# A change to a kernel

A Trainium2 kernel in Tile for eight cores. Each change is traced through the code before it is run; then its result is given, and at the end why.

## The inputs

From the reference program:

~~~python
kernel_name = 'mk_seq_postln_d1_jaxref_r8_26aad3'
_drawn_inputs = setup_float32
def setup_float32(seed: int=0):
    np.random.seed(seed)
    _w = jnp.asarray
    def _L0_attn_setup():
        import jax, jax.numpy as jnp
        import numpy as np
        import math
        NUM_HEADS = 8
        D_HEAD = 128
        DEPTH = 1
        LAMBDA_INIT = 0.8 - 0.6 * math.exp(-0.3 * DEPTH)
        EPS = 1e-05
        key = jax.random.key(0)
        ks = jax.random.split(key, 10)
        B, N, D = (2, 256, 128)
        s = 0.02
        return {'X': jax.random.normal(ks[0], (B, N, D), jnp.float32), 'Wq': jax.random.normal(ks[1], (2 * D_HEAD * NUM_HEADS, D), jnp.float32) * s, 'Wk': jax.random.normal(ks[2], (2 * D_HEAD * NUM_HEADS, D), jnp.float32) * s, 'Wv': jax.random.normal(ks[3], (2 * D_HEAD * NUM_HEADS, D), jnp.float32) * s, 'Wo': jax.random.normal(ks[4], (D, 2 * D_HEAD * NUM_HEADS), jnp.float32) * s, 'lambda_q1': jax.random.normal(ks[5], (NUM_HEADS, D_HEAD), jnp.float32) * 0.1, 'lambda_k1': jax.random.normal(ks[6], (NUM_HEADS, D_HEAD), jnp.float32) * 0.1, 'lambda_q2': jax.random.normal(ks[7], (NUM_HEADS, D_HEAD), jnp.float32) * 0.1, 'lambda_k2': jax.random.normal(ks[8], (NUM_HEADS, D_HEAD), jnp.float32) * 0.1, 'rms_scale': jnp.ones((2 * D_HEAD,), jnp.float32)}
    _L0_attn_in = _L0_attn_setup()
    def _L0_ffn_setup():
        import jax, jax.numpy as jnp
        import numpy as np
        NUM_EXPERTS = 8
        EXPERT_CAPACITY = 2.0
        key = jax.random.key(0)
        k1, k2, k3, k4 = jax.random.split(key, 4)
        B, T, C, H, E = (4, 512, 128, 512, NUM_EXPERTS)
        x = jax.random.normal(k1, (B, T, C), jnp.float32)
        gate_w = jax.random.normal(k2, (C, E), jnp.float32) * 0.02
        w1 = jax.random.normal(k3, (E, C, H), jnp.float32) * 0.02
        w2 = jax.random.normal(k4, (E, H, C), jnp.float32) * 0.02
        return {'x': x, 'gate_w': gate_w, 'w1': w1, 'w2': w2}
    _L0_ffn_in = _L0_ffn_setup()
    _d = {'L0_attn_X': _L0_attn_in['X'], 'L0_attn_Wq': _L0_attn_in['Wq'], 'L0_attn_Wk': _L0_attn_in['Wk'], 'L0_attn_Wv': _L0_attn_in['Wv'], 'L0_attn_Wo': _L0_attn_in['Wo'], 'L0_attn_lambda_q1': _L0_attn_in['lambda_q1'], 'L0_attn_lambda_k1': _L0_attn_in['lambda_k1'], 'L0_attn_lambda_q2': _L0_attn_in['lambda_q2'], 'L0_attn_lambda_k2': _L0_attn_in['lambda_k2'], 'L0_attn_rms_scale': _L0_attn_in['rms_scale'], 'L0_ffn_gate_w': _L0_ffn_in['gate_w'], 'L0_ffn_w1': _L0_ffn_in['w1'], 'L0_ffn_w2': _L0_ffn_in['w2']}
    _x0 = _d['L0_attn_X']
    _d['L0_attn_X'] = jax.random.normal(jax.random.fold_in(jax.random.key(0), 1), (2, 1024, 128), dtype=_x0.dtype)
    del _x0
    return _d
def setup_float32(seed=0):
    import zlib
    import numpy as np
    out = dict(_drawn_inputs(seed))
    spreads = {'L0_attn_rms_scale': (1.0, 0.2)}
    factors = {'L0_attn_lambda_k2': 3.025, 'L0_ffn_gate_w': 5.373, 'L0_ffn_w1': 4.805, 'L0_ffn_w2': 4.739}
    for name, (base, spread) in spreads.items():
        noise = np.random.default_rng([zlib.crc32(name.encode()), seed]).standard_normal(out[name].shape)
        drawn = base * np.exp(spread * noise) if base else spread * noise
        out[name] = jnp.asarray(drawn.astype(out[name].dtype))
    for name, factor in factors.items():
        out[name] = (out[name] * factor).astype(out[name].dtype)
    return out
def setup_inputs():
    return {k: jnp.asarray(v).astype(jnp.bfloat16) for k, v in setup_float32(0).items()}
~~~

## The kernel

This version passes the check below. Lines that stand in the diff are not repeated here, as marked.

~~~python
import math
import concourse.bass as bass
from concourse import mybir
from concourse.masks import make_identity
F32 = mybir.dt.float32
F16 = mybir.dt.float16
BF = mybir.dt.bfloat16
ALU = mybir.AluOpType
ACTF = mybir.ActivationFunctionType
ENG = mybir.EngineType
LAMBDA_INIT = 0.8 - 0.6 * math.exp(-0.3)
SCALE = 1.0 / math.sqrt(128.0)
EPS = 1e-5
GROUP = [list(range(8))]
ROUNDS = 4
CAND = 32
WAYS = CAND + 1
def input_shard_spec():
# ... lines 19 to 24 stand in the diff
    with tc.sbuf_pool(name="cst", bufs=1) as cst, tc.sbuf_pool(name="work", bufs=3) as work:
        wqo = cst.tile([128, 2, 128], BF, name="wqo")
        wko = cst.tile([128, 2, 128], BF, name="wko")
        wvo = cst.tile([128, 2, 128], BF, name="wvo")
# ... lines 29 to 35 stand in the diff
        gw = cst.tile([128, 8], BF, name="gw")
        gs = cst.tile([128, 2], BF, name="gs")
# ... lines 38 to 131 stand in the diff
                for j in range(2):
# ... lines 133 to 154 stand in the diff
                )
                dl = cst.tile([8, 8], F32, name="dl")
# ... lines 157 to 170 stand in the diff
            def qk(i):
# ... lines 172 to 196 stand in the diff
                for j in range(2):
                    t1 = work.tile([128, 128], F32, tag="t1", name="t1")
                    nc.vector.tensor_scalar(t1[:], us[:, j, 0, 0:128], rs[:, j, 0:1], None, op0=ALU.mult)
                    nc.vector.scalar_tensor_tensor(
                        out=P[:, j], in0=us[:, j, 1, 0:128], scalar=rs[:, j, 1:2], in1=t1[:], op0=ALU.mult, op1=ALU.add
                    )
                PP[h] = [P]
            def post_t(h):
                P = PP[h][0]
                tp = misc([128, 2, 128], F16, tag="mA", name="tp")
                for j in range(2):
                    nc.tensor.transpose(tp[:, j], P[:, j], idh[:, 0:128])
                PT = work.tile([128, 2, 128], F16, tag="PT", name="PT")
                nc.vector.tensor_copy(PT[:], tp[:])
                PP[h].append(PT)
            def post_gn(h):
                P, PT = PP[h]
                ss = work.tile([128, 2], F32, tag="ss", name="ss")
# ... lines 215 to 221 stand in the diff
                    nc.vector.tensor_tensor_reduce(
                        out=junk[:], in0=gns[j][:, 0:128], in1=P[:, j], scale=1.0 / 256, scalar=EPS,
# ... lines 224 to 234 stand in the diff
                        op0=ALU.mult, op1=ALU.add,
# ... lines 236 to 385 stand in the diff
                    for k in range(2):
                        nc.tensor.matmul(
# ... lines 388 to 419 stand in the diff
                )
        with tc.collective(replica_groups=GROUP, shared_outs=[allo[:]], sems=1) as cc:
            (recv,) = cc.sems
            cc.remote_dma_broadcast_einops(
                allo[:], fin[:].rearrange("p j d -> p (j d)"), remote_sem=recv, repeat="R p f -> S p R f"
# ... lines 425 to 429 stand in the diff
~~~

## The check

Each version is built for the chip and then run in the instruction-level simulator with its race detector on. The run must end, and the outputs must be finite and agree with the reference within bounds. A version can fail by a data race, a semaphore race, a deadlock, NaN or inf, wrong values, a read of memory that it has not written, or a refusal by the build. The simulator fills memory that was never written with NaN and refuses most reads of bytes that still belong to an earlier tile. Tile gives a tile its slot at its first write; tiles of one tag take their slots in the order in which the code first writes them, while other ready work may be reordered; a deadlock over slots is found when the kernel is built. The race detector takes semaphore waits and drains, with what follows from them, as order. Queue order serves between TensorE's matmuls and transposes, except in the row-tile case below; on another engine it does not order a compute instruction's write after an earlier compute instruction's read, whatever the distance. It also counts as data races, when nothing orders them, two engines on one PSUM bank and 32-partition quadrant, reads included; two matmuls from different row tiles of one tiling mode into one bank and quadrant; and two Pool instructions in which different Q7 cores both read or both write the same 16 partitions, the cores being counted from each operand's start partition. A wait on an engine's compute instruction covers its earlier compute instructions. Most reads of SBUF or PSUM bytes last written under another tensor's name are refused, padding included.

## Change 1, to the kernel above

~~~diff
--- before.py
+++ after.py
@@ -19,6 +19,9 @@
     return {"L0_attn_X": ("core_a", None, None)}
 def kernel(tc, ins, outs):
     nc = tc.nc
+    with tc.manual_schedule(engines={ENG.PE, ENG.Activation, ENG.DVE, ENG.Pool}):
+        kernel_body(tc, nc, ins, outs)
+def kernel_body(tc, nc, ins, outs):
     X = ins["L0_attn_X"]
     out = outs[0]
     pid = nc.partition_id()
@@ -29,7 +32,6 @@
         woo = cst.tile([128, 128, 2], BF, name="woo")
         wq0 = cst.tile([128, 2, 128], BF, name="wq0")
         wk0 = cst.tile([128, 2, 128], BF, name="wk0")
-        xo = cst.tile([128, 2, 128], BF, name="xo")
         xk = cst.tile([128, 8, 128], BF, name="xk")
         w1 = cst.tile([128, 8, 512], BF, name="w1")
         w2 = cst.tile([128, 8, 4, 128], BF, name="w2")
@@ -38,94 +40,122 @@
         lam4 = cst.tile([8, 4, 128], BF, name="lam4")
         Wq, Wk, Wv, Wo = (ins["L0_attn_W" + c] for c in "qkvo")
         hrow = bass.ds(pid * 256, 256)
-        nc.sync.dma_start(out=wq0[:], in_=Wq[0:256, :].rearrange("(m p) d -> p m d", m=2))
-        nc.scalar.dma_start(out=wk0[:], in_=Wk[0:256, :].rearrange("(m p) d -> p m d", m=2))
-        nc.gpsimd.dma_start(out=xo[:], in_=X[0, bass.ds((pid % 4) * 256, 256), :].rearrange("(p j) d -> p j d", j=2))
+        pairs = "(p j) d -> p j d"
+        nc.sync.dma_start(out=wq0[:], in_=Wq[0:256, :].rearrange(pairs, j=2))
+        nc.scalar.dma_start(out=wk0[:], in_=Wk[0:256, :].rearrange(pairs, j=2))
         nc.scalar.dma_start(out=xk[:], in_=X[0].rearrange("(p t) d -> p t d", t=8))
-        nc.sync.dma_start(out=wqo[:], in_=Wq[hrow, :].rearrange("(m p) d -> p m d", m=2))
-        nc.sync.dma_start(out=wko[:], in_=Wk[hrow, :].rearrange("(m p) d -> p m d", m=2))
-        nc.scalar.dma_start(out=wvo[:], in_=Wv[hrow, :].rearrange("(p j) d -> p j d", j=2))
-        nc.gpsimd.dma_start(out=woo[:], in_=Wo[:, hrow].rearrange("d (p j) -> d p j", j=2))
+        nc.sync.dma_start(out=wqo[:], in_=Wq[hrow, :].rearrange(pairs, j=2))
+        nc.scalar.dma_start(out=wko[:], in_=Wk[hrow, :].rearrange(pairs, j=2))
+        nc.sync.dma_start(out=woo[:], in_=Wo[:, hrow].rearrange("d (p j) -> d p j", j=2))
+        nc.scalar.dma_start(out=wvo[:], in_=Wv[hrow, :].rearrange(pairs, j=2))
+        nc.sync.dma_start(out=gw[:], in_=ins["L0_ffn_gate_w"][:, :])
         nc.sync.dma_start(out=gs[:], in_=ins["L0_attn_rms_scale"].rearrange("(p j) -> p j", j=2))
-        nc.sync.dma_start(out=gw[:], in_=ins["L0_ffn_gate_w"][:, :])
         for i, n in enumerate(("lambda_q1", "lambda_k1", "lambda_q2", "lambda_k2")):
             nc.sync.dma_start(out=lam4[:, i], in_=ins["L0_attn_" + n][:, :])
         nc.scalar.preload_act_table_set("natural_log_exp_and_others")
         idf = cst.tile([128, 128], F32, name="idf")
         idb = cst.tile([128, 128], BF, name="idb")
         idh = cst.tile([128, 136], F16, name="idh")
+        warm = cst.tile([128, 512], BF, name="warm")
         onesf = cst.tile([128, 128], F32, name="onesf")
+        onesb = cst.tile([128, 128], BF, name="onesb")
         onesh = cst.tile([128, 128], F16, name="onesh")
         mhalf = cst.tile([128, 2], F32, name="mhalf")
         epst = cst.tile([128, 1], F32, name="epst")
-        make_identity(nc, idf[:])
-        nc.vector.tensor_copy(idb[:], idf[:])
-        nc.vector.tensor_copy(idh[:, 0:128], idf[:])
+        xk1 = cst.tile([128, 8, 130], BF, name="xk1")
+        nc.vector.memset(warm[:], 0.0)
+        make_identity(nc, idb[:])
+        nc.vector.memset(onesb[:], 1.0)
         nc.vector.memset(onesf[:], 1.0)
         nc.vector.memset(onesh[:], 1.0)
         nc.vector.memset(mhalf[:], -0.5)
         nc.vector.memset(epst[:], EPS)
+        nc.vector.memset(xk1[:, :, 128:130], 1.0)
         ci = cst.tile([128, CAND], mybir.dt.int32, name="ci")
         nc.gpsimd.iota(ci[:], [[1, CAND]], base=1, channel_multiplier=0)
         cio = cst.tile([128, ROUNDS, CAND], F32, name="cio")
         for r in range(ROUNDS):
             nc.gpsimd.tensor_scalar(cio[:, r], ci[:], float(WAYS) ** -(r + 1), None, op0=ALU.mult)
-        xk1 = cst.tile([128, 8, 130], BF, name="xk1")
-        nc.gpsimd.memset(xk1[:, :, 128:130], 1.0)
-        nc.gpsimd.tensor_copy(xk1[:, :, 0:128], xk[:])
+        nc.vector.tensor_copy(idf[:], idb[:])
+        nc.vector.tensor_copy(idh[:, 0:128], idb[:])
+        nc.gpsimd.tensor_copy(xk1[:, 0:4, 0:128], xk[:, 0:4])
+        nc.gpsimd.tensor_copy(xk1[:, 4:8, 0:128], xk[:, 4:8])
         xT = cst.tile([128, 8, 128], BF, name="xT")
-        xoT = cst.tile([128, 256], BF, name="xoT")
-        xoTf = cst.tile([128, 256], F32, name="xoTf")
         M0 = cst.tile([128, 256], F16, name="M0")
-        own = cst.tile([128, 520], F16, name="own")
-        allw = cst.tile([128, 8, 520], F16, name="allw")
+        ownM = cst.tile([128, 256], F16, name="ownM")
+        ownG = cst.tile([128, 264], F16, name="ownG")
+        allM = cst.tile([128, 8, 256], F16, name="allM")
+        allG = cst.tile([128, 8, 264], F16, name="allG")
         QT = cst.tile([128, 8, 512], F16, name="QT")
         nlam = cst.tile([128, 8], F32, name="nlam")
         acc = cst.tile([128, 2, 136], F32, name="acc")
         gsf = cst.tile([128, 2], F32, name="gsf")
-        gwf = cst.tile([128, 8], F32, name="gwf")
         gwc = cst.tile([128, 8], F32, name="gwc")
+        gwl = cst.tile([128, 8], F16, name="gwl")
         woT = cst.tile([128, 2, 136], F16, name="woT")
+        own_t = bass.ds((pid % 4) * 2, 2)
+        x1 = cst.tile([128, 2, 128], F32, name="x1")
+        x1b = cst.tile([128, 2, 128], BF, name="x1b")
+        x1T = cst.tile([128, 256], BF, name="x1T")
+        p = cst.tile([128, 2, 8], F32, name="p")
+        pall = cst.tile([128, 8, 16], F32, name="pall")
+        pown = cst.tile([128, 8, 2], F32, name="pown")
+        tall = cst.tile([128, 8, 2], F32, name="tall")
+        wm = cst.tile([128, 2, 8], F32, name="wm")
+        z = cst.tile([128, 2, 128], F32, name="z")
+        fin = cst.tile([128, 2, 128], BF, name="fin")
+        allo = cst.tile([128, 8, 256], BF, name="allo")
         with tc.psum_pool(name="pS", bufs=3) as pS, tc.psum_pool(name="pU", bufs=3) as pU, tc.psum_pool(
             name="pM", bufs=1
-        ) as pM, tc.manual_schedule(engines={ENG.PE, ENG.Activation}):
+        ) as pM:
             def misc(shape, dt, tag="mA", name="misc"):
                 return pM.tile(shape, dt, tag=tag, name=name)
+            def heat(n, tag):
+                t = misc([128, 512], F32, tag=tag, name="heat")
+                for _ in range(n):
+                    nc.tensor.matmul(t[:], lhsT=warm[:, 0:128], rhs=warm[:], start=True, stop=True)
+            def maps(t, wq, wk):
+                for j in range(2):
+                    for m in range(2):
+                        nc.tensor.matmul(
+                            t[:, m], lhsT=wq[m * 64 : m * 64 + 64, j], rhs=wk[m * 64 : m * 64 + 64, j],
+                            start=(j == 0 and m == 0), stop=(j == 1 and m == 1), skip_group_check=True,
+                        )
+            heat(6, "mB")
             t = misc([128, 2, 128], F32, name="pm0")
-            for m in range(2):
-                nc.tensor.matmul(t[:, m], lhsT=wq0[:, m], rhs=wk0[:, m], start=True, stop=True)
+            maps(t, wq0, wk0)
             nc.vector.tensor_copy(M0[:], t[:].rearrange("p m d -> p (m d)"))
-            t = misc([128, 2, 128], BF, tag="mB", name="pxo")
-            for j in range(2):
-                nc.tensor.transpose(t[:, j], xo[:, j], idb[:])
-            nc.vector.tensor_copy(xoT[:], t[:].rearrange("p j q -> p (j q)"))
             def emit_q(h, src):
-                t = misc([128, 512], F32, tag="mB", name="pq")
+                t = pS.tile([128, 512], F32, tag="S", name="pq")
                 for m in range(2):
                     nc.tensor.matmul(
-                        t[:, m * 256 : m * 256 + 256], lhsT=src[:, m * 128 : m * 128 + 128], rhs=xoT[:],
-                        start=True, stop=True,
-                    )
-                nc.vector.tensor_copy(QT[:, h], t[:])
+                        t[:, m * 256 : m * 256 + 256].rearrange("p (j q) -> p j q", j=2),
+                        lhsT=src[:, m * 128 : m * 128 + 128], rhs=xT[:, own_t], start=True, stop=True,
+                    )
+                if h == 0:
+                    nc.scalar.copy(QT[:, h, 0:256], t[:, 0:256])
+                    nc.vector.tensor_copy(QT[:, h, 256:512], t[:, 256:512])
+                else:
+                    nc.vector.tensor_copy(QT[:, h], t[:])
             t = pS.tile([128, 8, 128], BF, tag="S", name="pxk")
             for j in range(8):
                 nc.tensor.transpose(t[:, j], xk[:, j], idb[:])
             nc.scalar.copy(xT[:, 0:4], t[:, 0:4])
-            nc.scalar.copy(xT[:, 4:8], t[:, 4:8])
+            nc.vector.tensor_copy(xT[:, 4:8], t[:, 4:8])
             emit_q(0, M0)
-            def own_head():
+            def own_maps():
+                t = misc([128, 2, 128], F32, tag="mA", name="pmo")
+                maps(t, wqo, wko)
+                nc.vector.tensor_copy(ownM[:], t[:].rearrange("p m d -> p (m d)"))
+            def own_gate():
                 nc.vector.tensor_copy(gsf[:], gs[:])
-                nc.vector.tensor_copy(gwf[:], gw[:])
-                t = misc([128, 2, 128], F32, tag="mA", name="pmo")
-                for m in range(2):
-                    nc.tensor.matmul(t[:, m], lhsT=wqo[:, m], rhs=wko[:, m], start=True, stop=True)
-                nc.vector.tensor_copy(own[:, 0:256], t[:].rearrange("p m d -> p (m d)"))
                 t = misc([128, 8], F32, tag="mB", name="pgm")
-                nc.tensor.matmul(t[:], lhsT=onesf[:], rhs=gwf[:], start=True, stop=True)
+                nc.tensor.matmul(t[:], lhsT=onesb[:], rhs=gw[:], start=True, stop=True)
                 nc.vector.scalar_tensor_tensor(
-                    out=gwc[:], in0=t[:], scalar=-1.0 / 128, in1=gwf[:], op0=ALU.mult, op1=ALU.add
+                    out=gwc[:], in0=t[:], scalar=-1.0 / 128, in1=gw[:], op0=ALU.mult, op1=ALU.add
                 )
                 nc.vector.tensor_copy(idh[:, 128:136], gwc[:])
+            def own_wo():
                 t = misc([128, 2, 136], F32, tag="mA", name="pwo")
                 for j in range(2):
                     nc.tensor.matmul(t[:, j], lhsT=woo[:, :, j], rhs=idh[:], start=True, stop=True)
@@ -133,22 +163,25 @@
                     nc.vector.tensor_scalar(
                         woT[:, j], t[:, j], gsf[:, j : j + 1], 1.0 - LAMBDA_INIT, op0=ALU.mult, op1=ALU.mult
                     )
+            def own_gn():
                 t = misc([128, 264], F32, tag="mB", name="pgn")
                 for j in range(2):
                     nc.tensor.matmul(t[:, 0:128], lhsT=wvo[:, j], rhs=wvo[:, j], start=(j == 0), stop=(j == 1))
                 for j in range(2):
                     nc.tensor.matmul(t[:, 128:264], lhsT=wvo[:, j], rhs=woT[:, j], start=(j == 0), stop=(j == 1))
-                nc.vector.tensor_copy(own[:, 256:520], t[:])
-            def lam_and_acc():
+                nc.vector.tensor_copy(ownG[:], t[:])
+            ls = cst.tile([8, 2], F32, name="ls")
+            le = cst.tile([8, 2], F32, name="le")
+            def lam_a():
                 pr = work.tile([8, 128], F32, name="pr")
-                ls = cst.tile([8, 2], F32, name="ls")
                 for i in range(2):
                     nc.vector.tensor_tensor_reduce(
                         out=pr[:], in0=lam4[:, 2 * i], in1=lam4[:, 2 * i + 1], scale=1.0, scalar=0.0,
                         op0=ALU.mult, op1=ALU.add, accum_out=ls[:, i : i + 1],
                     )
-                le = cst.tile([8, 2], F32, name="le")
                 nc.scalar.activation(le[:], ls[:], ACTF.Exp)
+                nc.vector.tensor_tensor(gwl[:], gwc[:], idh[:, 128:136], op=ALU.subtract)
+            def lam_b():
                 nl8 = cst.tile([8, 1], F32, name="nl8")
                 nc.vector.scalar_tensor_tensor(
                     out=nl8[:], in0=le[:, 1:2], scalar=-LAMBDA_INIT, in1=le[:, 0:1], op0=ALU.add, op1=ALU.subtract
@@ -157,14 +190,15 @@
                 nc.vector.tensor_scalar(dl[:], idf[0:8, 0:8], nl8[:], None, op0=ALU.mult)
                 t = misc([128, 3, 8], F32, name="plam")
                 nc.tensor.matmul(t[:, 0], lhsT=onesf[0:8, :], rhs=dl[:], start=True, stop=True)
-                nc.vector.tensor_copy(xoTf[:], xoT[:])
-                for j in range(2):
-                    nc.tensor.matmul(
-                        t[:, 1 + j], lhsT=xoTf[:, j * 128 : j * 128 + 128], rhs=gwc[:], start=True, stop=True
-                    )
+                for j in range(2):
+                    for k, g in enumerate((idh[:, 128:136], gwl[:])):
+                        nc.tensor.matmul(
+                            t[:, 1 + j], lhsT=xT[:, bass.ds((pid % 4) * 2 + j, 1), :].rearrange("p o q -> p (o q)"),
+                            rhs=g, start=(k == 0), stop=(k == 1),
+                        )
                 nc.vector.tensor_copy(nlam[:], t[:, 0])
                 nc.vector.tensor_copy(acc[:, :, 128:136], t[:, 1:3])
-                nc.vector.tensor_copy(acc[:, :, 0:128], xo[:])
+                nc.vector.tensor_copy(acc[:, :, 0:128], xk[:, own_t])
             U = {}
             E = {}
             PP = {}
@@ -172,25 +206,28 @@
                 h, kt = divmod(i, 8)
                 s = pS.tile([128, 512], F32, tag="S", name="S")
                 nc.tensor.matmul(s[:], lhsT=xT[:, kt], rhs=QT[:, h], start=True, stop=True)
-                e = work.tile([128, 4, 128], F16, tag="E", bufs=5, name="E")
+                e = work.tile([128, 4, 128], F16, tag="E", bufs=8, name="E")
                 nc.scalar.activation(e[:].rearrange("p a q -> p (a q)"), s[:], ACTF.Exp, scale=SCALE)
                 E[i] = e
-            def pv(i):
+            def pv(i, js=(0, 1)):
                 h, kt = divmod(i, 8)
-                if kt == 0:
+                if kt == 0 and 0 in js:
                     U[h] = [pU.tile([128, 2, 129], F32, tag="U", name="U") for _ in range(2)]
-                e = E.pop(i)
-                for j in range(2):
+                e = E[i]
+                for j in js:
                     for m in range(2):
                         nc.tensor.matmul(
                             U[h][j][:, m], lhsT=e[:, m * 2 + j], rhs=xk1[:, kt, 0:129],
                             start=(kt == 0 and m == 0), stop=(kt == 7 and m == 1), skip_group_check=True,
                         )
+            def us_copy(h):
+                us = work.tile([128, 2, 2, 129], F32, tag="us", name="us")
+                for j in range(2):
+                    nc.vector.tensor_copy(us[:, j], U[h][j][:])
+                PP[h] = [us]
             def post_norm(h):
+                us = PP[h][0]
                 P = work.tile([128, 2, 128], F16, tag="P", name="P")
-                us = work.tile([128, 2, 2, 129], F32, tag="us", name="us")
-                for j in range(2):
-                    nc.vector.tensor_copy(us[:, j], U[h][j][:])
                 rs = work.tile([128, 2, 2], F32, tag="rs", name="rs")
                 nc.vector.reciprocal(rs[:], us[:, :, :, 128])
                 nc.vector.tensor_scalar(rs[:, :, 1], rs[:, :, 1], nlam[:, h : h + 1], None, op0=ALU.mult)
@@ -215,7 +252,7 @@
                 gns = []
                 for j in range(2):
                     gn = misc([128, 264], F32, tag="mA" if j == 0 else "mB", name="gn")
-                    nc.tensor.matmul(gn[:], lhsT=PT[:, j], rhs=allw[:, h, 256:520], start=True, stop=True)
+                    nc.tensor.matmul(gn[:], lhsT=PT[:, j], rhs=allG[:, h], start=True, stop=True)
                     gns.append(gn)
                 for j in range(2):
                     junk = work.tile([128, 128], F32, tag="junk", name="junk")
@@ -224,11 +261,10 @@
                         op0=ALU.mult, op1=ALU.add, accum_out=ss[:, j : j + 1],
                     )
                 r = work.tile([128, 2], F32, tag="r", name="r")
-                if h < 7:
-                    nc.gpsimd.tensor_tensor(r[:], ss[:], mhalf[:], op=ALU.pow)
-                else:
-                    nc.scalar.activation(r[:], ss[:], ACTF.Ln)
-                    nc.scalar.activation(r[:], r[:], ACTF.Exp, scale=-0.5)
+                nc.gpsimd.tensor_tensor(r[:], ss[:], mhalf[:], op=ALU.pow)
+                PP[h] = [gns, r]
+            def post_acc(h):
+                gns, r = PP[h]
                 for j in range(2):
                     nc.vector.scalar_tensor_tensor(
                         out=acc[:, j], in0=gns[j][:, 128:264], scalar=r[:, j : j + 1], in1=acc[:, j],
@@ -236,150 +272,149 @@
                     )
             NT = 64
             LAG = 2
-            for i in range(NT + LAG):
+            for i in range(NT):
                 h, kt = divmod(i, 8)
-                if i < NT:
-                    qk(i)
-                    if i == 1:
-                        own_head()
-                        with tc.collective(replica_groups=GROUP, shared_outs=[allw[:]], sems=1) as cc:
-                            (recv,) = cc.sems
-                            cc.remote_dma_broadcast_einops(
-                                allw[:], own[:], remote_sem=recv, repeat="R p f -> S p R f"
-                            )
-                            cc.wait_inc(recv, 16, acquire=[allw[:]])
-                        nc.sync.dma_start(out=w1[:], in_=ins["L0_ffn_w1"].rearrange("e c h -> c e h"))
-                        nc.sync.dma_start(out=w2[:], in_=ins["L0_ffn_w2"].rearrange("e (p k) c -> p e k c", k=4))
-                    if i == 4:
-                        lam_and_acc()
-                    if kt == 7 and h >= 1:
-                        post_t(h - 1)
-                    if kt == 2 and h >= 2:
-                        post_gn(h - 2)
-                    if kt == 5 and h < 7:
-                        emit_q(h + 1, allw[:, h + 1])
+                qk(i)
+                if i == 0:
+                    own_maps()
+                if i == 1:
+                    own_gate()
+                if i == 3:
+                    own_gn()
+                    with tc.collective(replica_groups=GROUP, shared_outs=[allM[:], allG[:]], sems=2) as cc:
+                        rm, rg = cc.sems
+                        cc.remote_dma_broadcast_einops(allM[:], ownM[:], remote_sem=rm, repeat="R p f -> S p R f")
+                        cc.remote_dma_broadcast_einops(allG[:], ownG[:], remote_sem=rg, repeat="R p f -> S p R f")
+                        cc.wait_inc(rm, 16, acquire=[allM[:]])
+                        cc.wait_inc(rg, 16, acquire=[allG[:]])
+                if i == 2:
+                    own_wo()
+                if i == 4:
+                    lam_a()
+                if i == 5:
+                    lam_b()
+                if kt == 0 and h >= 2:
+                    post_t(h - 2)
+                if kt == 1 and h >= 2:
+                    post_gn(h - 2)
                 if i >= LAG:
-                    pv(i - LAG)
-                    if (i - LAG) % 8 == 7:
-                        post_norm((i - LAG) // 8)
+                    if h < 7:
+                        pv(i - LAG)
+                    else:
+                        if kt < LAG:
+                            pv(i - LAG)
+                        else:
+                            pv(i - LAG, (0,))
+                            if kt >= LAG + 3:
+                                pv(i - LAG - 3, (1,))
+                    if kt == LAG - 1 and h >= 1:
+                        us_copy(h - 1)
+                if kt == (6 if h == 0 else 2) and h < 7:
+                    emit_q(h + 1, allM[:, h + 1])
+                if kt == 2 and h >= 2:
+                    post_acc(h - 2)
+                if kt == 2 and h >= 1:
+                    post_norm(h - 1)
+                if i == 12:
+                    nc.vector.memset(w1[0:1, 0, 0:1], 0.0)
+                    nc.vector.memset(w2[0:1, 0, 0, 0:1], 0.0)
+                    nc.sync.dma_start(out=w1[:], in_=ins["L0_ffn_w1"].rearrange("e c h -> c e h"))
+                    nc.sync.dma_start(out=w2[:], in_=ins["L0_ffn_w2"].rearrange("e (p k) c -> p e k c", k=4))
+                if i == 63:
+                    post_t(6)
+            for i in range(NT - LAG, NT):
+                pv(i, (0,))
+            for i in range(NT - LAG - 3, NT):
+                pv(i, (1,))
             post_gn(6)
-            post_t(7)
-            post_gn(7)
-        def ln_stats(src):
+            post_acc(6)
+            P = work.tile([128, 2, 128], F16, tag="P", name="P")
+            PT = work.tile([128, 2, 128], F16, tag="PT", name="PT")
+            tp = misc([128, 2, 128], F16, tag="mA", name="tp")
+            ss = work.tile([128, 2], F32, tag="ss", name="ss")
+            r = work.tile([128, 2], F32, tag="r", name="r")
+            rs = work.tile([128, 2, 2], F32, tag="rs", name="rs")
             st = work.tile([128, 2, 6], F32, tag="st", name="st")
             mv = work.tile([128, 2, 2], F32, tag="mv", name="mv")
-            rstd = work.tile([128, 2], F32, tag="rstd", name="rstd")
-            for j in range(2):
-                nc.vector.bn_stats(st[:, j], src[:, j, 0:128])
-            for j in range(2):
+            gns = []
+            def last_norm(j):
+                u = U[7][j]
+                nc.vector.reciprocal(rs[:, j], u[:, :, 128])
+                nc.vector.tensor_scalar(rs[:, j, 1:2], rs[:, j, 1:2], nlam[:, 7:8], None, op0=ALU.mult)
+                t1 = work.tile([128, 128], F32, tag="t1", name="t1")
+                nc.scalar.activation(t1[:], u[:, 0, 0:128], ACTF.Copy, scale=rs[:, j, 0:1])
+                nc.vector.scalar_tensor_tensor(
+                    out=P[:, j], in0=u[:, 1, 0:128], scalar=rs[:, j, 1:2], in1=t1[:], op0=ALU.mult, op1=ALU.add
+                )
+                nc.tensor.transpose(tp[:, j], P[:, j], idh[:, 0:128])
+            def last_gn(j):
+                nc.scalar.copy(PT[:, j], tp[:, j])
+                gn = pS.tile([128, 264], F32, tag="S", name="gn")
+                nc.tensor.matmul(gn[:], lhsT=PT[:, j], rhs=allG[:, 7], start=True, stop=True)
+                gns.append(gn)
+                junk = work.tile([128, 128], F32, tag="junk", name="junk")
+                nc.vector.tensor_tensor_reduce(
+                    out=junk[:], in0=gn[:, 0:128], in1=P[:, j], scale=1.0 / 256, scalar=EPS,
+                    op0=ALU.mult, op1=ALU.add, accum_out=ss[:, j : j + 1],
+                )
+                nc.scalar.activation(r[:, j : j + 1], ss[:, j : j + 1], ACTF.Ln)
+                nc.scalar.activation(r[:, j : j + 1], r[:, j : j + 1], ACTF.Exp, scale=-0.5)
+            def last_acc(j):
+                nc.vector.scalar_tensor_tensor(
+                    out=acc[:, j], in0=gns[j][:, 128:264], scalar=r[:, j : j + 1], in1=acc[:, j],
+                    op0=ALU.mult, op1=ALU.add,
+                )
+                nc.vector.bn_stats(st[:, j], acc[:, j, 0:128])
                 nc.vector.bn_aggr(mv[:, j], st[:, j])
-            nc.scalar.activation(rstd[:], mv[:, :, 1], ACTF.Ln, bias=epst[:])
-            nc.scalar.activation(rstd[:], rstd[:], ACTF.Exp, scale=-0.5)
-            return mv, rstd
-        x1 = cst.tile([128, 2, 128], F32, name="x1")
-        x1T = cst.tile([128, 256], BF, name="x1T")
-        p = cst.tile([128, 2, 8], F32, name="p")
-        pall = cst.tile([128, 8, 16], F32, name="pall")
-        pown = cst.tile([128, 4, 2, 2], F32, name="pown")
-        tall = cst.tile([128, 8, 2], F32, name="tall")
-        wm = cst.tile([128, 2, 8], F32, name="wm")
-        z = cst.tile([128, 2, 128], F32, name="z")
-        fin = cst.tile([128, 2, 128], BF, name="fin")
-        allo = cst.tile([128, 8, 256], BF, name="allo")
+            last_norm(0)
+            last_norm(1)
+            last_gn(0)
+            last_gn(1)
+            heat(8, "mB")
+            last_acc(0)
+            last_acc(1)
+        rstd = work.tile([128, 2], F32, name="rstd1")
         mxn = work.tile([128, 2], F32, name="mxn")
-        nc.vector.tensor_reduce(mxn[:], acc[:, :, 128:136], axis=mybir.AxisListType.X, op=ALU.max, negate=True)
-        mv, rstd = ln_stats(acc)
-        nb = work.tile([128, 2], F32, name="nb0")
-        nc.vector.tensor_tensor(nb[:], mxn[:], rstd[:], op=ALU.mult)
+        d = work.tile([128, 2, 8], F32, name="d")
+        nc.scalar.activation(rstd[:], mv[:, :, 1], ACTF.Ln, bias=epst[:])
+        nc.scalar.activation(rstd[:], rstd[:], ACTF.Exp, scale=-0.5)
+        nc.vector.tensor_reduce(mxn[:], acc[:, :, 128:136], axis=mybir.AxisListType.X, op=ALU.max)
+        nc.vector.tensor_tensor(
+            d[:], acc[:, :, 128:136], mxn[:].unsqueeze(2).to_broadcast([128, 2, 8]), op=ALU.subtract
+        )
         se = work.tile([128, 2], F32, name="se")
         pe = work.tile([128, 2, 8], F32, name="pe")
+        nc.vector.tensor_tensor(d[:], d[:], rstd[:].unsqueeze(2).to_broadcast([128, 2, 8]), op=ALU.mult)
+        nc.scalar.activation(pe[:], d[:], ACTF.Exp)
         for j in range(2):
-            nc.scalar.activation(
-                pe[:, j], acc[:, j, 128:136], ACTF.Exp, scale=rstd[:, j : j + 1], bias=nb[:, j : j + 1],
-                accum_out=se[:, j : j + 1],
+            nc.vector.tensor_scalar(
+                x1b[:, j], acc[:, j, 0:128], mv[:, j, 0:1], rstd[:, j : j + 1], op0=ALU.subtract, op1=ALU.mult
             )
+        nc.vector.tensor_reduce(se[:], pe[:], axis=mybir.AxisListType.X, op=ALU.add)
         rse = work.tile([128, 2], F32, name="rse")
         nc.vector.reciprocal(rse[:], se[:])
-        for j in range(2):
-            nc.vector.tensor_scalar(p[:, j], pe[:, j], rse[:, j : j + 1], None, op0=ALU.mult)
+        nc.vector.tensor_tensor(p[:], pe[:], rse[:].unsqueeze(2).to_broadcast([128, 2, 8]), op=ALU.mult)
         with tc.collective(replica_groups=GROUP, shared_outs=[pall[:]], sems=1) as cc:
             (recv,) = cc.sems
             cc.remote_dma_broadcast_einops(
                 pall[:], p[:].rearrange("p j e -> p (j e)"), remote_sem=recv, repeat="R p f -> S p R f"
             )
             cc.wait_inc(recv, 16, acquire=[pall[:]])
-        for j in range(2):
-            nc.vector.tensor_scalar(
-                x1[:, j], acc[:, j, 0:128], mv[:, j, 0:1], rstd[:, j : j + 1], op0=ALU.subtract, op1=ALU.mult
-            )
         with tc.psum_pool(name="pg", bufs=1, reuse_waits="tile") as pg, tc.psum_pool(
             name="ph", bufs=2, reuse_waits="tile"
         ) as ph, tc.psum_pool(name="py", bufs=1, reuse_waits="tile") as py:
-            t = pg.tile([128, 256], F32, tag="g0", name="x1Tp")
+            t = pg.tile([128, 256], BF, tag="g0", name="x1Tp")
             for j in range(2):
-                nc.tensor.transpose(t[:, j * 128 : j * 128 + 128], x1[:, j], idf[:])
-            nc.scalar.copy(x1T[:], t[:])
-            pv4 = pall[:].rearrange("p r (j e) -> p r j e", j=2)
-            nc.vector.tensor_copy(
-                pown[:], pv4[:, bass.ds((pid // 4) * 4, 4), :, bass.ds((pid % 4) * 2, 2)]
-            )
-            pb = pown[:].rearrange("p r j e -> p (r j) e").unsqueeze(3)
-            base = work.tile([128, 2], F32, tag="base", name="base")
-            nc.vector.memset(base[:], 0.0)
-            thr = work.tile([128, 2, CAND], F32, tag="thr", name="thr")
-            for e in range(2):
-                nc.vector.tensor_copy(thr[:, e], cio[:, 0])
-            for r in range(ROUNDS):
-                step = float(WAYS) ** -(r + 1)
-                cmp = work.tile([128, 8, 2, CAND], F16, tag="cmp", name="cmp")
-                cnt = pg.tile([128, 2, CAND], F32, tag="g1", name="cnt")
-                for k in range(2):
-                    nc.vector.tensor_tensor(
-                        cmp[:, k * 4 : k * 4 + 4],
-                        pb[:, k * 4 : k * 4 + 4].to_broadcast([128, 4, 2, CAND]),
-                        thr[:].unsqueeze(1).to_broadcast([128, 4, 2, CAND]),
-                        op=ALU.is_ge,
-                    )
-                for k in range(8):
-                    nc.tensor.matmul(
-                        cnt[:].rearrange("p e c -> p (e c)"), lhsT=onesh[:],
-                        rhs=cmp[:, k].rearrange("p e c -> p (e c)"), start=(k == 0), stop=(k == 7),
-                    )
-                if r + 1 < ROUNDS:
-                    pre = work.tile([128, 2, CAND], F32, tag="pre", name="pre")
-                    for e in range(2):
-                        nc.vector.tensor_scalar(pre[:, e], cio[:, r + 1], base[:, e : e + 1], None, op0=ALU.add)
-                kk = work.tile([128, 2], F32, tag="kk", name="kk")
-                for e in range(2):
-                    cj = work.tile([128, CAND], F32, tag="cj", name="cj")
-                    nc.vector.tensor_scalar(
-                        cj[:], cnt[:, e], 255.5, 0.0, op0=ALU.is_ge, op1=ALU.add, accum_out=kk[:, e : e + 1]
-                    )
-                if r + 1 < ROUNDS:
-                    thr = work.tile([128, 2, CAND], F32, tag="thr", name="thr")
-                    nc.vector.scalar_tensor_tensor(
-                        out=thr[:], in0=kk[:].unsqueeze(2).to_broadcast([128, 2, CAND]), scalar=step, in1=pre[:],
-                        op0=ALU.mult, op1=ALU.add,
-                    )
-                nb = work.tile([128, 2], F32, tag="base", name="nbase")
-                nc.vector.scalar_tensor_tensor(
-                    out=nb[:], in0=kk[:], scalar=step, in1=base[:], op0=ALU.mult, op1=ALU.add
-                )
-                base = nb
-            with tc.collective(replica_groups=GROUP, shared_outs=[tall[:]], sems=1) as cc:
-                (recv,) = cc.sems
-                cc.remote_dma_broadcast_einops(tall[:], base[:], remote_sem=recv, repeat="R p f -> S p R f")
-                cc.wait_inc(recv, 16, acquire=[tall[:]])
-            tv = tall[:, bass.ds((pid // 4) * 4, 4), :]
+                nc.tensor.transpose(t[:, j * 128 : j * 128 + 128], x1b[:, j], idb[:])
+            nc.vector.tensor_copy(x1T[:], t[:])
             for j in range(2):
-                nc.vector.tensor_tensor(
-                    wm[:, j].rearrange("p (r e) -> p r e", e=2), p[:, j].rearrange("p (r e) -> p r e", e=2), tv,
-                    op=ALU.is_ge,
-                )
-            nc.vector.tensor_tensor(wm[:], wm[:], p[:], op=ALU.mult)
-            Y = [py.tile([128, 8, 128], F32, tag="Y%d" % j, name="Y") for j in range(2)]
+                nc.gpsimd.tensor_scalar(
+                    x1[:, j], acc[:, j, 0:128], mv[:, j, 0:1], rstd[:, j : j + 1], op0=ALU.subtract, op1=ALU.mult
+                )
+            Y = [[py.tile([128, 4, 128], F32, tag="Y%d%d" % (g, j), name="Y") for j in range(2)] for g in range(2)]
             Ys = [cst.tile([128, 8, 128], BF, name="Ys%d" % j) for j in range(2)]
-            for e in range(8):
+            hts = {}
+            def f1(e):
                 hT = work.tile([128, 4, 256], BF, tag="hT", name="hT")
                 for k2 in range(2):
                     t = ph.tile([128, 2, 256], F32, tag="h", name="h")
@@ -388,32 +423,128 @@
                             t[:, k], lhsT=w1[:, e, bass.ds(2 * k2 + k, 128, 4)], rhs=x1T[:], start=True, stop=True
                         )
                     nc.scalar.activation(hT[:, 2 * k2 : 2 * k2 + 2], t[:], ACTF.Gelu)
+                hts[e] = hT
+            def f2(e):
+                hT = hts.pop(e)
                 for j in range(2):
                     for k in range(4):
                         nc.tensor.matmul(
-                            Y[j][:, e], lhsT=hT[:, k, j * 128 : j * 128 + 128], rhs=w2[:, e, k],
+                            Y[e // 4][j][:, e % 4], lhsT=hT[:, k, j * 128 : j * 128 + 128], rhs=w2[:, e, k],
                             start=(k == 0), stop=(k == 3),
                         )
-                if e % 4 == 3:
-                    for j in range(2):
-                        nc.scalar.copy(Ys[j][:, e - 3 : e + 1], Y[j][:, e - 3 : e + 1])
-            nc.scalar.preload_act_table_set("natural_log_exp_and_others")
-            zp = pg.tile([128, 2, 128], F32, tag="g0", name="zp")
+            S = {}
+            def search_init():
+                nc.vector.tensor_copy(
+                    pown[:].rearrange("p r j -> p (r j)").unsqueeze(2),
+                    pall[:].rearrange("p r (j e) -> p (r j) e", j=2)[:, :, bass.ds(pid, 1)],
+                )
+                base = work.tile([128, 2], F32, tag="base", name="base")
+                nc.vector.memset(base[:], 0.0)
+                S["base"] = base
+                S["thr"] = None
+            pb = pown[:].rearrange("p (b r) j -> p b (r j)", b=2).unsqueeze(3)
+            def search_cmp(r):
+                cmp = work.tile([128, 2, 8, CAND], F16, tag="cmp", name="cmp")
+                for b in range(2):
+                    th = cio[:, 0] if r == 0 else S["thr"][:, b]
+                    nc.vector.tensor_tensor(
+                        cmp[:, b], pb[:, b].to_broadcast([128, 8, CAND]),
+                        th.unsqueeze(1).to_broadcast([128, 8, CAND]), op=ALU.is_ge,
+                    )
+                if r + 1 < ROUNDS:
+                    pre = work.tile([128, 2, CAND], F32, tag="pre", name="pre")
+                    for b in range(2):
+                        nc.vector.tensor_scalar(pre[:, b], cio[:, r + 1], S["base"][:, b : b + 1], None, op0=ALU.add)
+                    S["pre"] = pre
+                S["cmp"] = cmp
+            def search_cnt(r):
+                step = float(WAYS) ** -(r + 1)
+                cmp = S["cmp"]
+                cnt = pg.tile([128, 2, CAND], F32, tag="g1", name="cnt")
+                for k in range(8):
+                    nc.tensor.matmul(cnt[:], lhsT=onesh[:], rhs=cmp[:, :, k], start=(k == 0), stop=(k == 7))
+                kk = work.tile([128, 2], F32, tag="kk", name="kk")
+                for b in range(2):
+                    cj = work.tile([128, CAND], F32, tag="cj", name="cj")
+                    nc.vector.tensor_scalar(
+                        cj[:], cnt[:, b], 255.5, 0.0, op0=ALU.is_ge, op1=ALU.add, accum_out=kk[:, b : b + 1]
+                    )
+                if r + 1 < ROUNDS:
+                    thr = work.tile([128, 2, CAND], F32, tag="thr", name="thr")
+                    nc.vector.scalar_tensor_tensor(
+                        out=thr[:], in0=kk[:].unsqueeze(2).to_broadcast([128, 2, CAND]), scalar=step, in1=S["pre"][:],
+                        op0=ALU.mult, op1=ALU.add,
+                    )
+                    S["thr"] = thr
+                nb = work.tile([128, 2], F32, tag="base", name="nbase")
+                nc.vector.scalar_tensor_tensor(
+                    out=nb[:], in0=kk[:], scalar=step, in1=S["base"][:], op0=ALU.mult, op1=ALU.add
+                )
+                S["base"] = nb
+            def ys(g, j, eng):
+                src, dst = Y[g][j][:], Ys[j][:, g * 4 : g * 4 + 4]
+                if eng is nc.scalar:
+                    nc.scalar.copy(dst, src)
+                else:
+                    eng.tensor_copy(dst, src)
+            f1(0)
+            f1(1)
+            search_init()
+            search_cmp(0)
+            f2(0)
+            search_cnt(0)
+            f1(2)
+            search_cmp(1)
+            f2(1)
+            search_cnt(1)
+            f1(3)
+            search_cmp(2)
+            f2(2)
+            search_cnt(2)
+            f1(4)
+            search_cmp(3)
+            f2(3)
+            ys(0, 0, nc.scalar)
+            search_cnt(3)
+            with tc.collective(replica_groups=GROUP, shared_outs=[tall[:]], sems=1) as cc:
+                (recv,) = cc.sems
+                cc.remote_dma_broadcast_einops(tall[:], S["base"][:], remote_sem=recv, repeat="R p f -> S p R f")
+                cc.wait_inc(recv, 16, acquire=[tall[:]])
+            f1(5)
+            f2(4)
+            ys(0, 1, nc.vector)
+            f1(6)
+            f2(5)
+            f1(7)
+            f2(6)
+            f2(7)
+            tv = tall[:, :, bass.ds(pid // 4, 1)].rearrange("p e o -> p o e").to_broadcast([128, 2, 8])
+            nc.vector.tensor_tensor(wm[:], p[:], tv, op=ALU.is_ge)
+            nc.vector.tensor_tensor(wm[:], wm[:], p[:], op=ALU.mult)
             D = cst.tile([128, 2, 8, 128], F16, name="D")
+            def diag(j, e, eng):
+                if eng is nc.scalar:
+                    nc.scalar.activation(D[:, j, e], idh[:, 0:128], ACTF.Copy, scale=wm[:, j, e : e + 1])
+                else:
+                    eng.tensor_scalar(D[:, j, e], idh[:, 0:128], wm[:, j, e : e + 1], None, op0=ALU.mult)
             for j in range(2):
                 for e in range(8):
-                    if e < 5:
-                        nc.vector.tensor_scalar(
-                            D[:, j, e], idh[:, 0:128], wm[:, j, e : e + 1], None, op0=ALU.mult
-                        )
-                    else:
-                        nc.scalar.activation(D[:, j, e], idh[:, 0:128], ACTF.Copy, scale=wm[:, j, e : e + 1])
+                    diag(j, e, nc.vector if e < 5 else nc.gpsimd)
+            ys(1, 0, nc.scalar)
+            ys(1, 1, nc.vector)
+            zp = pg.tile([128, 2, 128], F32, tag="g0", name="zp")
+            st = work.tile([128, 2, 6], F32, tag="st", name="st2")
+            mv = work.tile([128, 2, 2], F32, tag="mv", name="mv2")
+            rstd = work.tile([128, 2], F32, name="rstd2")
+            for j in range(2):
                 for e in range(8):
-                    nc.tensor.matmul(
-                        zp[:, j], lhsT=D[:, j, e], rhs=Ys[j][:, e], start=(e == 0), stop=(e == 7)
-                    )
+                    nc.tensor.matmul(zp[:, j], lhsT=D[:, j, e], rhs=Ys[j][:, e], start=(e == 0), stop=(e == 7))
                 nc.vector.tensor_tensor(z[:, j], zp[:, j], x1[:, j], op=ALU.add)
-            mv, rstd = ln_stats(z)
+                nc.vector.bn_stats(st[:, j], z[:, j])
+                nc.vector.bn_aggr(mv[:, j], st[:, j])
+            var = work.tile([128, 2], F32, name="var")
+            nc.vector.tensor_scalar(var[:], mv[:, :, 1], EPS, None, op0=ALU.add)
+            nc.gpsimd.tensor_tensor(rstd[:], var[:], mhalf[:], op=ALU.pow)
             for j in range(2):
                 nc.vector.tensor_scalar(
                     fin[:, j], z[:, j], mv[:, j, 0:1], rstd[:, j : j + 1], op0=ALU.subtract, op1=ALU.mult
@@ -425,5 +556,6 @@
             )
             cc.wait_inc(recv, 16, acquire=[allo[:]])
         nc.sync.dma_start(
-            out=out.rearrange("b n d -> (b n) d").rearrange("(r p j) d -> p r (j d)", r=8, j=2), in_=allo[:]
+            out=out.rearrange("b (p c j) d -> p b c (j d)", c=4, j=2),
+            in_=allo[:].rearrange("p (b c) f -> p b c f", b=2),
         )
~~~

### Trace

1. The hunks in the diff's order.
   - `manual_schedule` now covers PE, Activation, DVE and Pool around the whole body. `xo` goes.
   - The `Wq`, `Wk` and `Wv` loads use `"(p j) d -> p j d"`. New tiles are `warm`, `onesb`, `ownM`/`ownG`, `allM`/`allG` and `gwl`, and the tail tiles are created early.
   - `heat` and `maps` are new and use tags mA and mB. `emit_q` moves to tag S and reads `xT[:, own_t]`.
   - The own-head work is split into `own_maps`, `own_gate`, `own_wo` and `own_gn`. `lam_b` uses a two-term gate.
   - `E` has bufs=8, `pv` takes `js`, and `us_copy` and `post_acc` are split out.
   - The collective carries two broadcasts on `rm` and `rg`.
   - The last head is unrolled by `j`. LN1 and softmax are inlined.
   - The search handles one expert per core, and Y becomes four tiles. `diag` uses Pool, LN2 uses Pool pow, and the output DMA is rearranged.

2. PSUM space. In the attention phase pS has 3 slots, pU has 3, and mA and mB have one each, which is 8 banks. `U` is 2*129*4 = 1032 bytes, so one bank. In the FFN phase g0 and g1 take 2, h takes 2, and `Y00` to `Y11` take 2048 bytes each, so 4 banks. The total is 8, which fits.

3. Values in `maps`. With row = 2p+j, the first map's rows 0..127 sit at p 0..63 and the second's 128..255 at p 64..127. `wq[m * 64 : m * 64 + 64, j]` summed over j=0,1 gives each map its 128 rows. The contraction is the same as before, only permuted, and `wk` is permuted identically. The numbers are right.

4. Accumulation bits in `maps`. The issue order is (j0,m0), (j0,m1), (j1,m0), (j1,m1). Only the first has `start=True`, which clears the bank's bits. (j0,m1) finds clear bits on its own columns and overwrites. The j=1 pair adds. `skip_group_check=True` covers the interleaved groups. In issue order this is sound.

5. Is issue order enough for those four matmuls? The m=0 operands start at partition 0 and span 64. The m=1 operands start at 64 and span 64. The row position in the array comes from the start partition of `lhsT` and `rhs`, as the Trainium skill's TensorE page says, so these are two row tiles, (0,0) and (64,0), of the same 64-row tiling mode. The output `t[:, m]` is [128, 128] F32: m=0 fills bytes 0..511 and m=1 bytes 512..1023 of one 2 KiB bank, both over all four quadrants. The skill's PSUM page warns that different row tiles may not access one PSUM bank at the same time and that software must keep them apart; disjoint columns of one bank still collide.

6. Does anything separate them? `nc.tensor.matmul(t[:, m], ...)` is issued four times in a row with no instruction of another engine between. Nothing in (j0,m1) depends on a result that another engine makes from (j0,m0). Tile gives two TensorE instructions queue order only, and it leaves exactly the row-tile case to the author, who can give each row tile its own PSUM tile. Here `t = misc([128, 2, 128], F32, name="pm0")` is one tile for both. The check says queue order does not serve across row tiles. Every adjacent pair (m0 to m1, m1 to m0, m0 to m1) is therefore unordered in one bank and quadrant. This occurs at `maps(t, wq0, wk0)` near the kernel's start and again in `own_maps` at i=0. The removed code used K=128 (`lhsT=wq0[:, m]`), with no row tile.

7. Can a build fault come earlier, such as a slot cycle in the fixed order? `E` in head 7: at i=61, `pv(59, (0,))` and then `pv(56, (1,))`. Tiles 56..61 are live, which is 6. At i=63, `pv(58, (1,))` leaves 59..63 for the final loops. That is within 8.

8. `U`: `us_copy(h - 1)` runs at kt=1, after `pv(8h-1)`, and `U[h]` is first written at kt=2. `U[6]` is copied at i=57, `U[7][0]` is first written at i=58 and `U[7][1]` at i=61. No cycle.

9. mA and mB: `post_t(h-2)` takes mA at kt=0 and PT is copied out. `post_gn` takes mA and mB at kt=1, and `post_acc` frees them at kt=2. `emit_q` now draws from S, so it does not wait on mB. After the loop, `post_gn(6)`, `post_acc(6)`, `tp` in mA and `heat(8, "mB")` follow in order. The early `heat(6, "mB")` has no reader, and the next mB tile is written by the same engine.

10. `hT` has 3 slots: f1(0), f1(1), f2(0), f1(2), f2(1), f1(3) keeps at most two live before each new one. `cmp`, `thr` and `base` advance one per round. No cycle shows.

11. First reads. `gwl` is written in `lam_a` at i=4, after `own_gate` at i=1 wrote `gwc` and `idh[:, 128:136]`. `nlam` is written at i=5 and read at i=10. `xk1` columns 128:130 come from a DVE memset and the rest from two Pool copies. `pown` is filled whole in `search_init`. `allM` and `allG` each have their own semaphore and an `acquire`. Nothing is unwritten.

12. Operand rules. The Pool instructions read and write SBUF only (`acc`, `idh`, `wm`, `var`). The PE transposes match dtypes: `x1b` BF into a BF tile, and `P` F16 into `tp` F16. DVE instructions take one PSUM tensor each: `last_norm` has `u` and SBUF `t1`, `last_acc` has `gns` and `acc`. All are legal.

13. Search indexing. Rank e handles expert e: `bass.ds(pid, 1)` picks its column. `pown` [r, j] splits into b = r//4, eight blocks each. `tall[:, e, pid // 4]` is compared with `p[:, j, e]`. This is consistent with the output view `b (p c j)`, with r = 4b + c and own token tiles at `(pid % 4) * 2`.

14. Weighing. No slot cycle, illegal operand, unwritten read or wrong index was found. The `maps` matmuls stand unordered across row tiles in one bank and all quadrants, on every schedule and before any later work. The forecast is that the build completes and the race detector reports a PSUM data race between the row-0 and row-64 matmuls into `pm0`.

Verdict before the run: it fails with a data race (chance of passing: 6 in 100).

### Result

The version failed with a data race.

~~~text
concourse.bass_interp.WorkerRaceCondition: Worker process crashed during simulation: 1 (exit code 1), 2 (exit code 1), 3 (exit code 1), 4 (exit code 1), 5 (exit code 1), 6 (exit code 1), 7 (exit code 1), 8 (exit code 1)
Worker 1 raised bass_rust.PsumBankConflict: PSUM bank conflict (core 0): PE WRITE(pm0_207) and the earlier PE WRITE(pm0_207) both use PSUM bank 7, partitions 0-31, and nothing orders them: the earlier instruction is PE instruction #14 and engine PE is only synchronized with PE instructions through #0. PSUM collision: two Tensor Engine matmuls from different row tiles (stationary operands at SBUF partitions 0 and 64, tiling mode 64x128) write the same PSUM bank quadrant (partitions 0-127 and 0-127) without ordering. The PE array runs different row tiles of one tiling mode concurrently; on trn2  [cut]
Prior Instruction I-208 :  PE Matmult wait:S[DMAHW0_88]>=16 out=[dt.float32@pm0_207_set:[[256, 128], [1, 128]]] in=[dt.bfloat16@wk0_114_set:[[256, 64], [1, 128]], dt.bfloat16@wq0_113_set:[[256, 64], [1, 128]]] start_tensor_calc=True stop_tensor_calc=False tile_size=(64, 128) tile_position=(0, 0) ldweights=False  layer=timed_kernel
Current Instruction I-209 :  PE Matmult out=[dt.float32@pm0_207_set+128:[[256, 128], [1, 128]]] in=[dt.bfloat16@wk0_114_set+16384:[[256, 64], [1, 128]], dt.bfloat16@wq0_113_set+16384:[[256, 64], [1, 128]]] start_tensor_calc=False stop_tensor_calc=False tile_size=(64, 128) tile_position=(64, 0) ldweights=False  layer=timed_kernel
Prior Instruction Traceback:
File "kernel.py", line 23, in kernel
kernel_body(tc, nc, ins, outs)
File "kernel.py", line 126, in kernel_body
maps(t, wq0, wk0)
File "kernel.py", line 120, in maps
nc.tensor.matmul(
~~~

## Trying a fix

Steps 5 and 6 found this. I-208 and I-209 are the m=0 and m=1 matmuls at j=0 of `maps(t, wq0, wk0)`: row tiles (0, 0) and (64, 0), mode 64x128, both writing `pm0_207` in bank 7 unordered. `own_maps` repeats it. The fix gives each row tile its own bank.

~~~diff
--- before.py
+++ after.py
@@ -115,15 +115,18 @@
                 for _ in range(n):
                     nc.tensor.matmul(t[:], lhsT=warm[:, 0:128], rhs=warm[:], start=True, stop=True)
-            def maps(t, wq, wk):
+            def maps(dst, wq, wk):
+                ta = misc([128, 128], F32, tag="mA", name="pma")
+                tb = pS.tile([128, 128], F32, tag="S", name="pmb")
+                ts = (ta, tb)
                 for j in range(2):
                     for m in range(2):
                         nc.tensor.matmul(
-                            t[:, m], lhsT=wq[m * 64 : m * 64 + 64, j], rhs=wk[m * 64 : m * 64 + 64, j],
-                            start=(j == 0 and m == 0), stop=(j == 1 and m == 1), skip_group_check=True,
+                            ts[m][:], lhsT=wq[m * 64 : m * 64 + 64, j], rhs=wk[m * 64 : m * 64 + 64, j],
+                            start=(j == 0), stop=(j == 1),
                         )
+                for m in range(2):
+                    nc.vector.tensor_copy(dst[:, m * 128 : m * 128 + 128], ts[m][:])
             heat(6, "mB")
-            t = misc([128, 2, 128], F32, name="pm0")
-            maps(t, wq0, wk0)
-            nc.vector.tensor_copy(M0[:], t[:].rearrange("p m d -> p (m d)"))
+            maps(M0, wq0, wk0)
             def emit_q(h, src):
                 t = pS.tile([128, 512], F32, tag="S", name="pq")
@@ -145,7 +148,5 @@
             emit_q(0, M0)
             def own_maps():
-                t = misc([128, 2, 128], F32, tag="mA", name="pmo")
-                maps(t, wqo, wko)
-                nc.vector.tensor_copy(ownM[:], t[:].rearrange("p m d -> p (m d)"))
+                maps(ownM, wqo, wko)
             def own_gate():
                 nc.vector.tensor_copy(gsf[:], gs[:])
~~~

The row-0 matmuls now write an mA bank and the row-64 ones an S bank, so no bank is shared across row tiles; within each bank the two j matmuls keep one row position and queue order suffices. No PSUM bank is added. S gains one short-lived tile per call, freed by a DVE copy that waits only on these matmuls, so no slot cycle is expected. The main risk is a later fault that this early stop hid. Chance of passing: 77 in 100.

The patched version passed the check.

The pass confirms that separate banks close the race at both calls of `maps`, and that the added S tiles bring no slot cycle. No later fault was hidden. It does not isolate the `own_maps` hunk, and the patched version was not run on a chip. This cures the fault and keeps the 64-row split. It gives up one S slot for a short time per call, and the single copy becomes two DVE copies.

## Why change 1 failed

The rule that decides the case is in the Trainium skill's PSUM page: different row tiles may not access one bank at the same time, disjoint columns included, and software must keep them apart. Before the change, `lhsT=wq0[:, m]` took all 128 partitions, so there were no separate row tiles and queue order served. A chip would be harmed too: the page measured error 1004 at four or more fp32 columns per matmul, and these write 128.

The trace in hindsight. The forecast of the trace was right. Steps 5 and 6 decided it, and the first stop came at the pair they name. Step 4's "In issue order this is sound" covers the has_written bits alone, and step 5 goes on to question the order. The failing run confirms that the build completed, which settles step 7's doubt about a slot cycle in that version, but it says nothing of how the code after the stop runs. The patched version's pass speaks for the search, the softmax and the output layout, which the patch leaves unchanged. The collision in `own_maps` was never reached in a run; the patched version removes it through the same `maps`.

To carry over. When a contraction is cut into partition slices such as 0..63 and 64..127, derive each matmul's row tile from its operands' start partitions, and check that no two unordered matmuls from different row tiles of one tiling mode write the same PSUM bank and 32-partition quadrant.
